# A change to a kernel

A Trainium2 kernel in Tile for eight cores. Each change is traced through the code before it is run; then its result is given, and at the end why.

## The inputs

From the reference program:

~~~python
kernel_name = 'mk_adj_resnorm_d4_adj_r2_82d9f9'
~~~

The reference program's inputs, by name, type and shape, before any split over the cores:

~~~text
x: bfloat16 [4096, 64]
adj: bfloat16 [4096, 4096]
L0_gnn_weight: bfloat16 [64, 64]
L0_gnn_bias: bfloat16 [64]
L1_gnn_W1: bfloat16 [64, 64]
L1_gnn_wih1: bfloat16 [192, 64]
L1_gnn_whh1: bfloat16 [192, 64]
L1_gnn_bih1: bfloat16 [192]
L1_gnn_bhh1: bfloat16 [192]
L1_gnn_W2: bfloat16 [64, 64]
L1_gnn_wih2: bfloat16 [192, 64]
L1_gnn_whh2: bfloat16 [192, 64]
L1_gnn_bih2: bfloat16 [192]
L1_gnn_bhh2: bfloat16 [192]
L2_gnn_W: bfloat16 [64, 64]
L3_gnn_W: bfloat16 [64, 128]
~~~

## The kernel

This version passes the check below.

~~~python
import ml_dtypes
import numpy as np
import concourse.bass as bass
import concourse.tile as tile
from concourse import mybir
DT = mybir.dt
ALU = mybir.AluOpType
AF = mybir.ActivationFunctionType
AX = mybir.AxisListType
ET = mybir.EngineType
NB = 8
CUT = 100.0
EPS = 1e-5
def input_shard_spec():
    return {"adj": (("core_a", "core_b", "hbm"), None)}
def kernel(tc, ins, outs):
    nc = tc.nc
    bf, f32, i16 = DT.bfloat16, DT.float32, DT.int16
    x, adj = ins["x"], ins["adj"]
    out = outs[0]
    pe = nc.tensor
    eye = np.eye(128, dtype=np.float32)
    tri = np.zeros((128, 128), dtype=np.float32)
    for p in range(128):
        tri[p, :p] = -128.0
    cen = np.kron(np.eye(2), np.eye(64) - 1.0 / 64.0).astype(np.float32)
    consts_np = np.concatenate(
        [eye, tri, np.full((128, 128), -128.0, np.float32), -128.0 * eye, cen], axis=1
    ).astype(ml_dtypes.bfloat16)
    consts_d = nc.inline_tensor(consts_np, name="consts_np")
    with (
        tc.sbuf_pool(name="big", bufs=1) as big,
        tc.sbuf_pool(name="l0", bufs=3) as l0,
        tc.sbuf_pool(name="lw", bufs=2) as lw,
        tc.psum_pool(name="ps", bufs=1) as psp,
    ):
        banks = [psp.tile([128, 512], f32, name=f"bank{i}") for i in range(8)]
        consts = big.tile([128, 640], bf, name="consts")
        nc.scalar.dma_start(out=consts[:], in_=consts_d[:])
        ident = consts[:, 0:128]
        triw = consts[:, 128:256]
        onesw = consts[:, 256:384]
        m128 = consts[:, 384:512]
        cenw = consts[:, 512:640]
        xall = big.tile([128, NB, 256], bf, name="xall")
        adjr = [big.tile([128, 4, 512], bf, name=f"adjr{a}") for a in range(NB)]
        adjv = adj[:, :].rearrange("(p q) c -> p q c", q=4)
        sync_order = tc.manual_schedule(engines={ET.SP})
        sync_order.__enter__()
        for a in reversed(range(NB)):
            nc.sync.dma_start(out=adjr[a][:], in_=adjv[:, :, 512 * a : 512 * a + 512])
            if a == NB - 2:
                nc.sync.dma_start(out=xall[:], in_=x[:, :].rearrange("(a p t) f -> p a (t f)", a=NB, p=128))
        xown = big.tile([128, 4, 64], bf, name="xown")
        pid = nc.gpsimd.partition_id()
        nc.gpsimd.dma_start(
            out=xown[:], in_=x[bass.ds(pid * 512, 512), :].rearrange("(p t) f -> p t f", t=4)
        )
        zt = big.tile([128, 512], bf, name="zt")
        nc.vector.memset(zt[:], 0.0)
        ones64 = big.tile([128, 64], bf, name="ones64")
        nc.vector.memset(ones64[:], 1.0)
        ones2 = big.tile([2, 128], bf, name="ones2")
        nc.vector.memset(ones2[:], 1.0)
        epst = big.tile([128, 1], f32, name="epst")
        nc.vector.memset(epst[:], EPS)
        gath = [[big.tile([128, NB, 128], bf, name=f"gath{k}{c}") for c in range(2)] for k in range(5)]
        adjT = [big.tile([128, 4, 512], bf, name=f"adjT{a}") for a in range(NB)]
        def bd_load(name, n, src):
            t = big.tile([128, n, 128], bf, name=name)
            nc.gpsimd.memset(t[:], 0.0)
            for h in range(2):
                s = slice(64 * h, 64 * h + 64)
                nc.sync.dma_start(out=t[s, :, s], in_=src)
            return t
        one = lambda w: w[:, :].unsqueeze(1)
        w0 = bd_load("w0", 1, one(ins["L0_gnn_weight"]))
        b0 = big.tile([128, 1], bf, name="b0")
        for h in range(2):
            nc.sync.dma_start(
                out=b0[64 * h : 64 * h + 64, :], in_=ins["L0_gnn_bias"][:].rearrange("(f o) -> f o", o=1)
            )
        gru_in = []
        for k in (1, 2):
            wd = bd_load(f"W{k}", 1, one(ins[f"L1_gnn_W{k}"]))
            wih = bd_load(f"wih{k}", 3, ins[f"L1_gnn_wih{k}"][:, :].rearrange("(g o) f -> o g f", g=3))
            whh = bd_load(f"whh{k}", 3, ins[f"L1_gnn_whh{k}"][:, :].rearrange("(g o) f -> o g f", g=3))
            bt = big.tile([2, 4, 2, 64], bf, name=f"bt{k}")
            nc.gpsimd.memset(bt[:], 0.0)
            bi = ins[f"L1_gnn_bih{k}"][:].rearrange("(o g f) -> o g f", o=1, g=3)
            bh = ins[f"L1_gnn_bhh{k}"][:].rearrange("(o g f) -> o g f", o=1, g=3)
            for h in range(2):
                nc.sync.dma_start(out=bt[0:1, 0:3, h, :], in_=bi)
                nc.sync.dma_start(out=bt[1:2, 0:2, h, :], in_=bh[:, 0:2, :])
                nc.sync.dma_start(out=bt[1:2, 3, h, :], in_=bh[:, 2, :])
            gru_in.append((wd, wih, whh, bt))
        w2 = bd_load("w2", 1, one(ins["L2_gnn_W"]))
        w3 = bd_load("w3", 2, ins["L3_gnn_W"][:, :].rearrange("o (s f) -> o s f", s=2))
        sync_order.__exit__(None, None, None)
        def bview(i, n):
            return banks[i][:].bitcast(bf)[:, 0:n]
        def mm(o, lhsT, rhs, start, stop):
            pe.matmul(o, lhsT=lhsT, rhs=rhs, start=start, stop=stop, skip_group_check=True)
        w02T = big.tile([128, 256], bf, name="w02T")
        w02c = big.tile([128, 256], bf, name="w02c")
        w0c, w2c = w02c[:, 0:128], w02c[:, 128:256]
        w3c = big.tile([128, 2, 128], bf, name="w3c")
        gru = []
        prep = []
        def prep_a():
            ps = bview(6, 256)
            pe.transpose(ps[:, 0:128], w0[:, 0, :], ident)
            pe.transpose(ps[:, 128:256], w2[:, 0, :], ident)
            nc.vector.tensor_copy(w02T[:], ps)
        def prep_b():
            ps = banks[7][:, 0:256]
            mm(ps[:, 0:128], w02T[:, 0:128], cenw, True, True)
            mm(ps[:, 128:256], w02T[:, 128:256], cenw, True, True)
            nc.vector.tensor_copy(w02c[:], ps)
        def prep_c():
            ps = banks[6][:, 0:256]
            mm(ps[:, 0:128], w3[:, 0, :], cenw, True, True)
            mm(ps[:, 128:256], w3[:, 1, :], cenw, True, True)
            nc.vector.tensor_tensor(w3c[:, 0, :], ps[:, 0:128], cenw, op=ALU.add)
            nc.vector.tensor_copy(w3c[:, 1, :], ps[:, 128:256])
        prep += [prep_a, prep_b, prep_c]
        for k in range(2):
            wd, wih, whh, bt = gru_in[k]
            wihT = big.tile([128, 384], bf, name=f"wihT{k}")
            wh = big.tile([128, 3, 128], bf, name=f"wh{k}")
            WT = big.tile([128, 128], bf, name=f"WT{k}")
            wi = big.tile([128, 3, 128], bf, name=f"wi{k}")
            gru.append((wi, wh, bt))
            def p1(wih=wih, wihT=wihT):
                ps = bview(7, 384)
                for g in range(3):
                    pe.transpose(ps[:, 128 * g : 128 * g + 128], wih[:, g, :], ident)
                nc.vector.tensor_copy(wihT[:], ps)
            def p2(whh=whh, wh=wh):
                ps = bview(6, 384)
                for g in range(3):
                    pe.transpose(ps[:, 128 * g : 128 * g + 128], whh[:, g, :], ident)
                nc.scalar.copy(wh[:].rearrange("p g o -> p (g o)"), ps)
            def p3(wd=wd, WT=WT):
                ps = bview(7, 128)
                pe.transpose(ps, wd[:, 0, :], ident)
                nc.vector.tensor_copy(WT[:], ps)
            def p4(WT=WT, wihT=wihT, wi=wi):
                ps = banks[6][:, 0:384]
                mm(ps, WT[:], wihT[:], True, True)
                nc.scalar.copy(wi[:].rearrange("p g o -> p (g o)"), ps)
            prep += [p1, p2, p3, p4]
        vl0 = l0.tile([128, 512], bf, name="vl")
        nc.gpsimd.memset(vl0[:], 0.0)
        nc.gpsimd.memset(vl0[0:1, :], -CUT)
        vl = {0: vl0}
        M, S2, V, W, G = {}, {}, {}, {}, {}
        agg0 = banks[5][:, 0:256]
        def tr(k, t):
            a = NB - 1 - k
            i = (2 * k + t // 2) % 3
            if t == 0:
                M[k] = l0.tile([128, 4, 512], bf, name="m")
                S2[k] = l0.tile([128, 2, 512], bf, name="s2")
                V[k] = l0.tile([128, 512], bf, name="v")
                W[k] = l0.tile([128, 4, 512], i16, name="w")
            pt = bview(i, 1024).rearrange("p (t n) -> p t n", t=2)
            for q in range(4):
                o = 256 * (q % 2) + 128 * (q // 2)
                pe.transpose(pt[:, t % 2, o : o + 128], adjr[a][:, q, t::4], ident)
            if t % 2 == 1:
                dst = adjT[a][:, t - 1 : t + 1, :]
                if t == 3 and (k == 0 or k % 4 == 3):
                    nc.vector.tensor_copy(dst, pt)
                else:
                    nc.scalar.copy(dst, pt)
        def mask(k, tp):
            a = NB - 1 - k
            m = M[k]
            nc.vector.tensor_scalar(
                m[:, 2 * tp : 2 * tp + 2, :], adjT[a][:, 2 * tp : 2 * tp + 2, :], 0.0, None, op0=ALU.not_equal
            )
            nc.vector.tensor_tensor(S2[k][:, tp, :], m[:, 2 * tp, :], m[:, 2 * tp + 1, :], op=ALU.add)
            if tp == 1:
                eng = nc.vector if k == 0 else nc.gpsimd
                eng.tensor_tensor(V[k][:], S2[k][:, 0, :], S2[k][:, 1, :], op=ALU.add)
                if k < NB - 1:
                    vl[k + 1] = l0.tile([128, 512], bf, name="vl")
                    nc.gpsimd.tensor_tensor(vl[k + 1][:], vl[k][:], V[k][:], op=ALU.add)
        def chain(k, s):
            t = 3 - s
            ch = banks[3 + k % 2][:]
            if s == 0:
                mm(ch, onesw, vl[k][:], True, False)
                mm(ch, triw, V[k][:], False, True)
            else:
                mm(ch, m128, M[k][:, t + 1, :], False, True)
            if t != 0:
                G[k, t] = l0.tile([128, 512], i16, name="g")
                nc.scalar.activation(G[k, t][:], ch, AF.Relu)
            else:
                nc.vector.scalar_tensor_tensor(W[k][:, t, :], ch, 0.0, M[k][:, t, :], op0=ALU.max, op1=ALU.mult)
        def gate(k, s):
            t = 3 - s
            if t != 0:
                nc.vector.tensor_tensor(
                    W[k][:, t, :].bitcast(bf), G[k, t][:].bitcast(bf), M[k][:, t, :], op=ALU.mult
                )
        def agg(k, s):
            t, a = 3 - s, NB - 1 - k
            for h in range(2):
                mm(
                    agg0[64 * h : 64 * h + 64, :], xall[:, a, 64 * t : 64 * t + 64],
                    W[k][:, t, 256 * h : 256 * h + 256].bitcast(bf),
                    k == 0 and s == 0, k == NB - 1 and s == 3,
                )
        order = {ET.PE, ET.Activation, ET.DVE}
        with tc.manual_schedule(engines=order):
            for _ in range(5):
                mm(banks[7][:], zt[:, 0:128], zt[:], True, True)
            for t in range(4):
                tr(0, t)
            mask(0, 0)
            mask(0, 1)
            for t in range(4):
                tr(1, t)
            mask(1, 0)
            steps = {}
            for k in range(NB):
                for s in range(4):
                    steps[4 * k + (k % 2) + 2 * s] = (k, s)
            for u in range(39):
                if u - 2 in steps:
                    agg(*steps[u - 2])
                if u in steps:
                    chain(*steps[u])
                if u - 1 in steps:
                    gate(*steps[u - 1])
                kk, t = u // 4 + 2, u % 4
                if kk < NB:
                    tr(kk, t)
                if t == 0 and kk - 1 < NB:
                    mask(kk - 1, 1)
                if t == 3 and kk < NB:
                    mask(kk, 0)
                if u >= 26 and prep:
                    prep.pop(0)()
            while prep:
                prep.pop(0)()
        PN, TF, GT, AG = (4, 6), (4, 6), (2, 3), (0, 1)
        DPS = 7
        cs = [slice(0, 128), slice(128, 256)]
        with (
            tc.collective(
                replica_groups=[list(range(8))], shared_outs=[g[:] for gg in gath for g in gg], sems=10
            ) as cc,
            tc.manual_schedule(engines={ET.PE}),
        ):
            pairs = [(a, t) for a in range(NB) for t in range(4)]
            left = list(pairs)
            def fill(n):
                for _ in range(n):
                    if left:
                        a, t = left.pop(0)
                        for h in range(2):
                            mm(
                                banks[DPS][64 * h : 64 * h + 64, 0:256], ones64[:],
                                adjT[a][:, t, 256 * h : 256 * h + 256], (a, t) == (0, 0), not left,
                            )
                    else:
                        mm(banks[5][:, 0:256], zt[:, 0:128], zt[:, 0:256], True, True)
            def pn(c):
                return banks[PN[c]][:, 0:128]
            def tf(c, i=0):
                return banks[TF[c]][:].bitcast(bf)[:, 512 + 128 * i : 640 + 128 * i]
            def gt(c, i):
                return banks[GT[c]][:, 128 * i : 128 * i + 128]
            def ag(c):
                return banks[AG[c]][:, 0:128]
            def to_feat(node, c, dst, i=0, eng=None):
                pe.transpose(tf(c, i), node, ident)
                nc.scalar.copy(dst, tf(c, i))
            def layer_norm(c, outs_):
                ss = lw.tile([128, 2], f32, name=f"ss{c}")
                for h in range(2):
                    sq = lw.tile([128, 64], bf, name=f"sq{c}{h}")
                    v = pn(c)[:, 64 * h : 64 * h + 64]
                    nc.scalar.activation(sq[:], v, AF.Square, accum_out=ss[:, h : h + 1])
                sd = lw.tile([128, 2], f32, name=f"sd{c}")
                nc.scalar.activation(sd[:], ss[:], AF.Sqrt, bias=epst[:], scale=1.0 / 64.0)
                rs = lw.tile([128, 2], f32, name=f"rs{c}")
                nc.vector.reciprocal(rs[:], sd[:])
                pv = pn(c).rearrange("p (h f) -> p h f", h=2)
                for o, ex in outs_:
                    sc = rs
                    if ex is not None:
                        sc = lw.tile([128, 2], f32, name=f"rse{c}")
                        nc.vector.tensor_tensor(sc[:], rs[:], ex, op=ALU.mult)
                    nc.vector.tensor_tensor(
                        o.rearrange("p (h f) -> p h f", h=2), pv,
                        sc[:].unsqueeze(2).to_broadcast([128, 2, 64]), op=ALU.mult,
                    )
            def send(k, c, payload):
                cc.remote_dma_broadcast_einops(
                    gath[k][c][:], payload, remote_sem=cc.sems[2 * k + c], repeat="R p f -> S p R f"
                )
            def recv(k):
                for c in range(2):
                    cc.wait_inc(cc.sems[2 * k + c], 16, acquire=[gath[k][c][:]])
            def spmm(k, p, c, start, stop):
                for a in range(NB):
                    for t in range(2):
                        for h in range(2):
                            mm(
                                ag(c)[64 * h : 64 * h + 64, :], gath[k][p][:, a, 64 * t : 64 * t + 64],
                                adjT[a][:, 2 * p + t, 256 * h + 128 * c : 256 * h + 128 * c + 128],
                                start and (a, t) == (0, 0), stop and (a, t) == (NB - 1, 1),
                            )
            def node(name):
                return big.tile([128, 2, 128], bf, name=name)
            def feat(name):
                return big.tile([128, 256], bf, name=name)
            xoT = feat("xoT")
            xown2 = xown[:].rearrange("p (c h) f -> p c (h f)", c=2)
            for c in range(2):
                pe.transpose(tf(c), xown2[:, c, :], ident)
                nc.vector.tensor_scalar(xoT[:, cs[c]], tf(c), b0[:], None, op0=ALU.add)
            agg0s = feat("agg0s")
            for c in range(2):
                (nc.scalar.mul if c else nc.vector.tensor_scalar_mul)(
                    agg0s[:, cs[c]], agg0[:, cs[c]], float(2.0 ** (127 - CUT))
                )
            x1, x1T = node("x1"), feat("x1T")
            for c in range(2):
                mm(pn(c), xoT[:, cs[c]], cenw, True, False)
                mm(pn(c), agg0s[:, cs[c]], w0c, False, True)
            for c in range(2):
                layer_norm(c, [(x1[:, c, :], None)])
                send(0, c, x1[:, c, :])
            recv(0)
            fill(9)
            for c in range(2):
                to_feat(x1[:, c, :], c, x1T[:, cs[c]])
            def gru_pre(k, c, hT):
                wi, wh, bt = gru[k]
                for i in range(4):
                    mm(gt(c, i), bt[:, i, :, :].rearrange("o h f -> o (h f)"), ones2[:], i == 0, False)
                    if i != 2:
                        mm(gt(c, i), wh[:, min(i, 2), :], hT[:, cs[c]], False, i == 3)
            def gru_post(k, c, hT):
                wi, wh, bt = gru[k]
                ags = lw.tile([128, 128], bf, name=f"ags{c}")
                nc.vector.tensor_copy(ags[:], ag(c))
                for i in (0, 2, 1):
                    mm(gt(c, i), wi[:, i, :], ags[:], False, True)
                r = lw.tile([128, 128], f32, name=f"r{c}")
                nc.scalar.activation(r[:], gt(c, 0), AF.Sigmoid)
                z = lw.tile([128, 128], bf, name=f"z{c}")
                nc.scalar.activation(z[:], gt(c, 1), AF.Sigmoid)
                omz = lw.tile([128, 128], bf, name=f"omz{c}")
                nc.scalar.activation(omz[:], gt(c, 1), AF.Sigmoid, scale=-1.0)
                t1 = lw.tile([128, 128], f32, name=f"t1{c}")
                nc.vector.tensor_tensor(t1[:], r[:], gt(c, 3), op=ALU.mult)
                t2 = lw.tile([128, 128], f32, name=f"t2{c}")
                nc.vector.tensor_tensor(t2[:], t1[:], gt(c, 2), op=ALU.add)
                zx = lw.tile([128, 128], bf, name=f"zx{c}")
                nc.vector.tensor_tensor(zx[:], z[:], hT[:, cs[c]], op=ALU.mult)
                n = lw.tile([128, 128], bf, name=f"n{c}")
                nc.scalar.activation(n[:], t2[:], AF.Tanh)
                t3 = lw.tile([128, 128], bf, name=f"t3{c}")
                nc.vector.tensor_tensor(t3[:], omz[:], n[:], op=ALU.mult)
                return t3, zx
            for c in range(2):
                gru_pre(0, c, x1T)
            fill(7)
            for c in range(2):
                spmm(0, 0, c, True, False)
            spmm(0, 1, 0, False, True)
            tz = [gru_post(0, 0, x1T)]
            spmm(0, 1, 1, False, True)
            tz.append(gru_post(0, 1, x1T))
            fill(4)
            h1, h1T = node("h1"), feat("h1T")
            for c in range(2):
                t3, zx = tz[c]
                mm(pn(c), zx[:], ident, True, False)
                mm(pn(c), t3[:], ident, False, True)
                nc.vector.tensor_scalar(h1[:, c, :], pn(c), 0.0, None, op0=ALU.max)
                send(1, c, h1[:, c, :])
                fill(4)
            recv(1)
            for c in range(2):
                to_feat(h1[:, c, :], c, h1T[:, cs[c]])
            for c in range(2):
                gru_pre(1, c, h1T)
            fill(len(left))
            deg = big.tile([128, 256], f32, name="deg")
            rdeg = big.tile([128, 256], f32, name="rdeg")
            dcl = big.tile([128, 256], f32, name="dcl")
            dsq = big.tile([128, 256], f32, name="dsq")
            dinv = big.tile([128, 256], f32, name="dinv")
            dinvb = big.tile([128, 256], bf, name="dinvb")
            nc.vector.tensor_scalar(deg[:], banks[DPS][:, 0:256], 1.0, None, op0=ALU.add)
            for c in range(2):
                nc.vector.reciprocal(rdeg[:, cs[c]], deg[:, cs[c]])
            nc.vector.tensor_scalar(dcl[:], rdeg[:], 0.0, 1e35, op0=ALU.max, op1=ALU.min)
            nc.scalar.activation(dsq[:], dcl[:], AF.Sqrt)
            nc.vector.scalar_tensor_tensor(dinv[:], deg[:], 0.0, dsq[:], op0=ALU.is_gt, op1=ALU.mult)
            nc.vector.tensor_copy(dinvb[:], dinv[:])
            dnode = big.tile([128, 2, 2], f32, name="dnode")
            for c in range(2):
                spmm(1, 0, c, True, False)
            spmm(1, 1, 0, False, True)
            for c in range(2):
                pe.transpose(tf(c, 1), dinvb[:, cs[c]], ident)
                nc.vector.tensor_copy(dnode[:, c, :], tf(c, 1).rearrange("p (h f) -> p h f", h=2)[:, :, 0])
            tz = [gru_post(1, 0, h1T)]
            spmm(1, 1, 1, False, True)
            tz.append(gru_post(1, 1, h1T))
            x2, y2, x2T, y2T = node("x2"), node("y2"), feat("x2T"), feat("y2T")
            for c in range(2):
                mm(pn(c), x1T[:, cs[c]], cenw, True, False)
            fill(4)
            for c in range(2):
                t3, zx = tz[c]
                hp = lw.tile([128, 128], bf, name=f"hp{c}")
                nc.vector.tensor_tensor(hp[:], t3[:], zx[:], op=ALU.add)
                hr = lw.tile([128, 128], bf, name=f"hr{c}")
                nc.vector.tensor_scalar(hr[:], hp[:], 0.0, None, op0=ALU.max)
                mm(pn(c), hr[:], cenw, False, True)
                fill(2)
            for c in range(2):
                layer_norm(c, [(y2[:, c, :], dnode[:, c, :]), (x2[:, c, :], None)])
                send(2, c, y2[:, c, :])
            recv(2)
            fill(4)
            for c in range(2):
                to_feat(y2[:, c, :], c, y2T[:, cs[c]])
                to_feat(x2[:, c, :], c, x2T[:, cs[c]], i=1)
            fill(6)
            def tail(k, scale, w):
                for c in range(2):
                    spmm(k, 0, c, k != 2, False)
                for c in range(2):
                    spmm(k, 1, c, False, True)
                    ags = lw.tile([128, 128], bf, name=f"ags{c}")
                    nc.vector.tensor_tensor(ags[:], ag(c), scale[:, cs[c]], op=ALU.mult)
                    if c == 0:
                        a0 = ags
                    else:
                        fill(1)
                    if c == 1:
                        mm(pn(0), a0[:], w, False, True)
                        fill(2)
                        mm(pn(1), ags[:], w, False, True)
                fill(6)
            for c in range(2):
                mm(ag(c), ident, y2T[:, cs[c]], True, False)
                mm(pn(c), x2T[:, cs[c]], cenw, True, False)
            tail(2, dinv, w2c)
            x3, x3T = node("x3"), feat("x3T")
            for c in range(2):
                layer_norm(c, [(x3[:, c, :], None)])
                send(3, c, x3[:, c, :])
            recv(3)
            for c in range(2):
                to_feat(x3[:, c, :], c, x3T[:, cs[c]])
            for c in range(2):
                mm(pn(c), x3T[:, cs[c]], w3c[:, 0, :], True, False)
            fill(8)
            tail(3, rdeg, w3c[:, 1, :])
            x4 = node("x4")
            for c in range(2):
                layer_norm(c, [(x4[:, c, :], None)])
                send(4, c, x4[:, c, :])
            recv(4)
            outv = out[:, :].rearrange("(a p c h) f -> c p a (h f)", a=NB, p=128, c=2)
            for c in range(2):
                (nc.scalar if c else nc.sync).dma_start(out=outv[c], in_=gath[4][c][:])
~~~

## The check

Each version is built for the chip and then run in the instruction-level simulator with its race detector on. The run must end, and the outputs must be finite and agree with the reference within bounds. A version can fail by a data race, a semaphore race, a deadlock, NaN or inf, wrong values, a read of memory that it has not written, or a refusal by the build. The simulator fills memory that was never written with NaN and refuses most reads of bytes that still belong to an earlier tile. Tile gives a tile its slot at its first write; tiles of one tag take their slots in the order in which the code first writes them, while other ready work may be reordered; a deadlock over slots is found when the kernel is built. The race detector takes semaphore waits and drains, with what follows from them, as order. Queue order serves between TensorE's matmuls and transposes, except in the row-tile case below; on another engine it does not order a compute instruction's write after an earlier compute instruction's read, whatever the distance. It also counts as data races, when nothing orders them, two engines on one PSUM bank and 32-partition quadrant, reads included; two matmuls from different row tiles of one tiling mode into one bank and quadrant; and two Pool instructions in which different Q7 cores both read or both write the same 16 partitions, the cores being counted from each operand's start partition. A wait on an engine's compute instruction covers its earlier compute instructions. Most reads of SBUF or PSUM bytes last written under another tensor's name are refused, padding included.

## Change 1, to the kernel above

~~~diff
--- before.py
+++ after.py
@@ -24,8 +24,11 @@
     for p in range(128):
         tri[p, :p] = -128.0
     cen = np.kron(np.eye(2), np.eye(64) - 1.0 / 64.0).astype(np.float32)
+    sel = np.zeros((128, 512), dtype=np.float32)
+    for row, slot in ((0, 0), (1, 1), (2, 2), (3, 0), (4, 1), (5, 3)):
+        sel[row, 128 * slot : 128 * slot + 128] = 1.0
     consts_np = np.concatenate(
-        [eye, tri, np.full((128, 128), -128.0, np.float32), -128.0 * eye, cen], axis=1
+        [eye, tri, np.full((128, 128), -128.0, np.float32), -128.0 * eye, cen, sel], axis=1
     ).astype(ml_dtypes.bfloat16)
     consts_d = nc.inline_tensor(consts_np, name="consts_np")
     with (
@@ -35,22 +38,27 @@
         tc.psum_pool(name="ps", bufs=1) as psp,
     ):
         banks = [psp.tile([128, 512], f32, name=f"bank{i}") for i in range(8)]
-        consts = big.tile([128, 640], bf, name="consts")
-        nc.scalar.dma_start(out=consts[:], in_=consts_d[:])
+        consts = big.tile([128, 1152], bf, name="consts")
         ident = consts[:, 0:128]
         triw = consts[:, 128:256]
         onesw = consts[:, 256:384]
         m128 = consts[:, 384:512]
         cenw = consts[:, 512:640]
+        selw = consts[:, 640:1152]
+        nc.scalar.preload_act_table(AF.Abs_reciprocal_sqrt)
         xall = big.tile([128, NB, 256], bf, name="xall")
         adjr = [big.tile([128, 4, 512], bf, name=f"adjr{a}") for a in range(NB)]
         adjv = adj[:, :].rearrange("(p q) c -> p q c", q=4)
         sync_order = tc.manual_schedule(engines={ET.SP})
         sync_order.__enter__()
-        for a in reversed(range(NB)):
+        nc.sync.dma_start(out=consts[:, 0:512], in_=consts_d[:, 0:512])
+        def load_adj(a):
             nc.sync.dma_start(out=adjr[a][:], in_=adjv[:, :, 512 * a : 512 * a + 512])
-            if a == NB - 2:
-                nc.sync.dma_start(out=xall[:], in_=x[:, :].rearrange("(a p t) f -> p a (t f)", a=NB, p=128))
+        load_adj(7)
+        load_adj(6)
+        nc.sync.dma_start(out=consts[:, 512:1152], in_=consts_d[:, 512:1152])
+        nc.sync.dma_start(out=xall[:], in_=x[:, :].rearrange("(a p t) f -> p a (t f)", a=NB, p=128))
+        load_adj(5)
         xown = big.tile([128, 4, 64], bf, name="xown")
         pid = nc.gpsimd.partition_id()
         nc.gpsimd.dma_start(
@@ -60,8 +68,6 @@
         nc.vector.memset(zt[:], 0.0)
         ones64 = big.tile([128, 64], bf, name="ones64")
         nc.vector.memset(ones64[:], 1.0)
-        ones2 = big.tile([2, 128], bf, name="ones2")
-        nc.vector.memset(ones2[:], 1.0)
         epst = big.tile([128, 1], f32, name="epst")
         nc.vector.memset(epst[:], EPS)
         gath = [[big.tile([128, NB, 128], bf, name=f"gath{k}{c}") for c in range(2)] for k in range(5)]
@@ -75,27 +81,33 @@
             return t
         one = lambda w: w[:, :].unsqueeze(1)
         w0 = bd_load("w0", 1, one(ins["L0_gnn_weight"]))
-        b0 = big.tile([128, 1], bf, name="b0")
+        w2 = bd_load("w2", 1, one(ins["L2_gnn_W"]))
+        load_adj(4)
+        w3 = bd_load("w3", 2, ins["L3_gnn_W"][:, :].rearrange("o (s f) -> o s f", s=2))
+        b0 = big.tile([128, 1], f32, name="b0")
+        b0r = big.tile([128, 1], bf, name="b0r")
         for h in range(2):
             nc.sync.dma_start(
-                out=b0[64 * h : 64 * h + 64, :], in_=ins["L0_gnn_bias"][:].rearrange("(f o) -> f o", o=1)
+                out=b0r[64 * h : 64 * h + 64, :], in_=ins["L0_gnn_bias"][:].rearrange("(f o) -> f o", o=1)
             )
+        nc.gpsimd.tensor_copy(b0[:], b0r[:])
+        load_adj(3)
         gru_in = []
         for k in (1, 2):
-            wd = bd_load(f"W{k}", 1, one(ins[f"L1_gnn_W{k}"]))
             wih = bd_load(f"wih{k}", 3, ins[f"L1_gnn_wih{k}"][:, :].rearrange("(g o) f -> o g f", g=3))
             whh = bd_load(f"whh{k}", 3, ins[f"L1_gnn_whh{k}"][:, :].rearrange("(g o) f -> o g f", g=3))
-            bt = big.tile([2, 4, 2, 64], bf, name=f"bt{k}")
+            load_adj(4 - 2 * k)
+            wd = bd_load(f"W{k}", 1, one(ins[f"L1_gnn_W{k}"]))
+            bt = big.tile([128, 2, 64], bf, name=f"bt{k}")
             nc.gpsimd.memset(bt[:], 0.0)
-            bi = ins[f"L1_gnn_bih{k}"][:].rearrange("(o g f) -> o g f", o=1, g=3)
-            bh = ins[f"L1_gnn_bhh{k}"][:].rearrange("(o g f) -> o g f", o=1, g=3)
-            for h in range(2):
-                nc.sync.dma_start(out=bt[0:1, 0:3, h, :], in_=bi)
-                nc.sync.dma_start(out=bt[1:2, 0:2, h, :], in_=bh[:, 0:2, :])
-                nc.sync.dma_start(out=bt[1:2, 3, h, :], in_=bh[:, 2, :])
+            for i, nm in ((0, "bih"), (3, "bhh")):
+                for h in range(2):
+                    nc.sync.dma_start(
+                        out=bt[i : i + 3, h, :], in_=ins[f"L1_gnn_{nm}{k}"][:].rearrange("(g f) -> g f", g=3)
+                    )
+            if k == 1:
+                load_adj(1)
             gru_in.append((wd, wih, whh, bt))
-        w2 = bd_load("w2", 1, one(ins["L2_gnn_W"]))
-        w3 = bd_load("w3", 2, ins["L3_gnn_W"][:, :].rearrange("o (s f) -> o s f", s=2))
         sync_order.__exit__(None, None, None)
         def bview(i, n):
             return banks[i][:].bitcast(bf)[:, 0:n]
@@ -108,7 +120,7 @@
         gru = []
         prep = []
         def prep_a():
-            ps = bview(6, 256)
+            ps = bview(7, 256)
             pe.transpose(ps[:, 0:128], w0[:, 0, :], ident)
             pe.transpose(ps[:, 128:256], w2[:, 0, :], ident)
             nc.vector.tensor_copy(w02T[:], ps)
@@ -118,7 +130,7 @@
             mm(ps[:, 128:256], w02T[:, 128:256], cenw, True, True)
             nc.vector.tensor_copy(w02c[:], ps)
         def prep_c():
-            ps = banks[6][:, 0:256]
+            ps = banks[7][:, 0:256]
             mm(ps[:, 0:128], w3[:, 0, :], cenw, True, True)
             mm(ps[:, 128:256], w3[:, 1, :], cenw, True, True)
             nc.vector.tensor_tensor(w3c[:, 0, :], ps[:, 0:128], cenw, op=ALU.add)
@@ -137,7 +149,7 @@
                     pe.transpose(ps[:, 128 * g : 128 * g + 128], wih[:, g, :], ident)
                 nc.vector.tensor_copy(wihT[:], ps)
             def p2(whh=whh, wh=wh):
-                ps = bview(6, 384)
+                ps = bview(7, 384)
                 for g in range(3):
                     pe.transpose(ps[:, 128 * g : 128 * g + 128], whh[:, g, :], ident)
                 nc.scalar.copy(wh[:].rearrange("p g o -> p (g o)"), ps)
@@ -146,7 +158,7 @@
                 pe.transpose(ps, wd[:, 0, :], ident)
                 nc.vector.tensor_copy(WT[:], ps)
             def p4(WT=WT, wihT=wihT, wi=wi):
-                ps = banks[6][:, 0:384]
+                ps = banks[7][:, 0:384]
                 mm(ps, WT[:], wihT[:], True, True)
                 nc.scalar.copy(wi[:].rearrange("p g o -> p (g o)"), ps)
             prep += [p1, p2, p3, p4]
@@ -170,7 +182,7 @@
                 pe.transpose(pt[:, t % 2, o : o + 128], adjr[a][:, q, t::4], ident)
             if t % 2 == 1:
                 dst = adjT[a][:, t - 1 : t + 1, :]
-                if t == 3 and (k == 0 or k % 4 == 3):
+                if t == 3 and k % 2 == 0:
                     nc.vector.tensor_copy(dst, pt)
                 else:
                     nc.scalar.copy(dst, pt)
@@ -182,38 +194,42 @@
             )
             nc.vector.tensor_tensor(S2[k][:, tp, :], m[:, 2 * tp, :], m[:, 2 * tp + 1, :], op=ALU.add)
             if tp == 1:
-                eng = nc.vector if k == 0 else nc.gpsimd
+                eng = nc.vector if k in (0, NB - 1) else nc.gpsimd
                 eng.tensor_tensor(V[k][:], S2[k][:, 0, :], S2[k][:, 1, :], op=ALU.add)
                 if k < NB - 1:
                     vl[k + 1] = l0.tile([128, 512], bf, name="vl")
                     nc.gpsimd.tensor_tensor(vl[k + 1][:], vl[k][:], V[k][:], op=ALU.add)
-        def chain(k, s):
-            t = 3 - s
-            ch = banks[3 + k % 2][:]
-            if s == 0:
+        def chain(k, t, bank, base):
+            ch = banks[bank][:]
+            if base:
                 mm(ch, onesw, vl[k][:], True, False)
                 mm(ch, triw, V[k][:], False, True)
+                if t == 1:
+                    mm(ch, m128, S2[k][:, 1, :], False, True)
             else:
                 mm(ch, m128, M[k][:, t + 1, :], False, True)
             if t != 0:
                 G[k, t] = l0.tile([128, 512], i16, name="g")
                 nc.scalar.activation(G[k, t][:], ch, AF.Relu)
-            else:
-                nc.vector.scalar_tensor_tensor(W[k][:, t, :], ch, 0.0, M[k][:, t, :], op0=ALU.max, op1=ALU.mult)
-        def gate(k, s):
-            t = 3 - s
+        def gate(k, t, bank):
             if t != 0:
                 nc.vector.tensor_tensor(
                     W[k][:, t, :].bitcast(bf), G[k, t][:].bitcast(bf), M[k][:, t, :], op=ALU.mult
                 )
-        def agg(k, s):
-            t, a = 3 - s, NB - 1 - k
-            for h in range(2):
-                mm(
-                    agg0[64 * h : 64 * h + 64, :], xall[:, a, 64 * t : 64 * t + 64],
-                    W[k][:, t, 256 * h : 256 * h + 256].bitcast(bf),
-                    k == 0 and s == 0, k == NB - 1 and s == 3,
+            else:
+                nc.vector.scalar_tensor_tensor(
+                    W[k][:, t, :], banks[bank][:], 0.0, M[k][:, t, :], op0=ALU.max, op1=ALU.mult
                 )
+        def agg(k):
+            a = NB - 1 - k
+            for t in reversed(range(4)):
+                for h in range(2):
+                    mm(
+                        agg0[64 * h : 64 * h + 64, :], xall[:, a, 64 * t : 64 * t + 64],
+                        W[k][:, t, 256 * h : 256 * h + 256].bitcast(bf),
+                        k == 0 and t == 3, k == NB - 1 and t == 0,
+                    )
+        CH = (3, 4, 6)
         order = {ET.PE, ET.Activation, ET.DVE}
         with tc.manual_schedule(engines=order):
             for _ in range(5):
@@ -226,16 +242,32 @@
                 tr(1, t)
             mask(1, 0)
             steps = {}
-            for k in range(NB):
-                for s in range(4):
-                    steps[4 * k + (k % 2) + 2 * s] = (k, s)
-            for u in range(39):
-                if u - 2 in steps:
-                    agg(*steps[u - 2])
-                if u in steps:
-                    chain(*steps[u])
-                if u - 1 in steps:
-                    gate(*steps[u - 1])
+            for k in range(6):
+                for i in range(4):
+                    steps[4 * k + 3 * i] = [(k, 3 - i, CH[k % 3], i == 0)]
+            b6, b7 = (3, 1), (4, 2)
+            for u, st in (
+                (24, [(6, 3, b6[0], True)]),
+                (25, [(6, 1, b6[1], True)]),
+                (27, [(6, 2, b6[0], False)]),
+                (28, [(6, 0, b6[1], False), (7, 3, b7[0], True)]),
+                (29, [(7, 1, b7[1], True)]),
+                (30, [(7, 2, b7[0], False)]),
+                (31, [(7, 0, b7[1], False)]),
+            ):
+                steps[u] = steps.get(u, []) + st
+            late = {u: [] for u in range(40)}
+            for u, st in steps.items():
+                for k, t, bank, base in st:
+                    late[u + (1 if t == 0 or u >= 24 else 2)].append((k, t, bank))
+            aggs = {4 * k + 12: k for k in range(5)} | {31: 5, 32: 6, 33: 7}
+            for u in range(34):
+                for st in steps.get(u, []):
+                    chain(*st)
+                for st in late[u]:
+                    gate(*st)
+                if u in aggs:
+                    agg(aggs[u])
                 kk, t = u // 4 + 2, u % 4
                 if kk < NB:
                     tr(kk, t)
@@ -243,10 +275,8 @@
                     mask(kk - 1, 1)
                 if t == 3 and kk < NB:
                     mask(kk, 0)
-                if u >= 26 and prep:
+                if u >= 19 and prep:
                     prep.pop(0)()
-            while prep:
-                prep.pop(0)()
         PN, TF, GT, AG = (4, 6), (4, 6), (2, 3), (0, 1)
         DPS = 7
         cs = [slice(0, 128), slice(128, 256)]
@@ -286,10 +316,8 @@
                     sq = lw.tile([128, 64], bf, name=f"sq{c}{h}")
                     v = pn(c)[:, 64 * h : 64 * h + 64]
                     nc.scalar.activation(sq[:], v, AF.Square, accum_out=ss[:, h : h + 1])
-                sd = lw.tile([128, 2], f32, name=f"sd{c}")
-                nc.scalar.activation(sd[:], ss[:], AF.Sqrt, bias=epst[:], scale=1.0 / 64.0)
                 rs = lw.tile([128, 2], f32, name=f"rs{c}")
-                nc.vector.reciprocal(rs[:], sd[:])
+                nc.scalar.activation(rs[:], ss[:], AF.Abs_reciprocal_sqrt, bias=epst[:], scale=1.0 / 64.0)
                 pv = pn(c).rearrange("p (h f) -> p h f", h=2)
                 for o, ex in outs_:
                     sc = rs
@@ -307,8 +335,8 @@
             def recv(k):
                 for c in range(2):
                     cc.wait_inc(cc.sems[2 * k + c], 16, acquire=[gath[k][c][:]])
-            def spmm(k, p, c, start, stop):
-                for a in range(NB):
+            def spmm(k, p, c, start, stop, part=range(NB)):
+                for a in part:
                     for t in range(2):
                         for h in range(2):
                             mm(
@@ -338,19 +366,20 @@
                 layer_norm(c, [(x1[:, c, :], None)])
                 send(0, c, x1[:, c, :])
             recv(0)
-            fill(9)
+            fill(6)
             for c in range(2):
                 to_feat(x1[:, c, :], c, x1T[:, cs[c]])
             def gru_pre(k, c, hT):
                 wi, wh, bt = gru[k]
-                for i in range(4):
-                    mm(gt(c, i), bt[:, i, :, :].rearrange("o h f -> o (h f)"), ones2[:], i == 0, False)
-                    if i != 2:
-                        mm(gt(c, i), wh[:, min(i, 2), :], hT[:, cs[c]], False, i == 3)
-            def gru_post(k, c, hT):
-                wi, wh, bt = gru[k]
+                mm(banks[GT[c]][:], bt[:].rearrange("o h f -> o (h f)"), selw, True, False)
+                for i in (0, 1, 3):
+                    mm(gt(c, i), wh[:, min(i, 2), :], hT[:, cs[c]], False, i == 3)
+            def evac(c):
                 ags = lw.tile([128, 128], bf, name=f"ags{c}")
                 nc.vector.tensor_copy(ags[:], ag(c))
+                return ags
+            def gru_post(k, c, hT, ags):
+                wi, wh, bt = gru[k]
                 for i in (0, 2, 1):
                     mm(gt(c, i), wi[:, i, :], ags[:], False, True)
                 r = lw.tile([128, 128], f32, name=f"r{c}")
@@ -372,13 +401,15 @@
                 return t3, zx
             for c in range(2):
                 gru_pre(0, c, x1T)
-            fill(7)
+            fill(4)
             for c in range(2):
                 spmm(0, 0, c, True, False)
             spmm(0, 1, 0, False, True)
-            tz = [gru_post(0, 0, x1T)]
-            spmm(0, 1, 1, False, True)
-            tz.append(gru_post(0, 1, x1T))
+            ags = evac(0)
+            spmm(0, 1, 1, False, False, range(0, 5))
+            tz = [gru_post(0, 0, x1T, ags)]
+            spmm(0, 1, 1, False, True, range(5, NB))
+            tz.append(gru_post(0, 1, x1T, evac(1)))
             fill(4)
             h1, h1T = node("h1"), feat("h1T")
             for c in range(2):
@@ -403,8 +434,8 @@
             nc.vector.tensor_scalar(deg[:], banks[DPS][:, 0:256], 1.0, None, op0=ALU.add)
             for c in range(2):
                 nc.vector.reciprocal(rdeg[:, cs[c]], deg[:, cs[c]])
-            nc.vector.tensor_scalar(dcl[:], rdeg[:], 0.0, 1e35, op0=ALU.max, op1=ALU.min)
-            nc.scalar.activation(dsq[:], dcl[:], AF.Sqrt)
+            nc.vector.tensor_scalar(dcl[:], deg[:], 1e-35, None, op0=ALU.max)
+            nc.scalar.activation(dsq[:], dcl[:], AF.Abs_reciprocal_sqrt)
             nc.vector.scalar_tensor_tensor(dinv[:], deg[:], 0.0, dsq[:], op0=ALU.is_gt, op1=ALU.mult)
             nc.vector.tensor_copy(dinvb[:], dinv[:])
             dnode = big.tile([128, 2, 2], f32, name="dnode")
@@ -414,9 +445,11 @@
             for c in range(2):
                 pe.transpose(tf(c, 1), dinvb[:, cs[c]], ident)
                 nc.vector.tensor_copy(dnode[:, c, :], tf(c, 1).rearrange("p (h f) -> p h f", h=2)[:, :, 0])
-            tz = [gru_post(1, 0, h1T)]
-            spmm(1, 1, 1, False, True)
-            tz.append(gru_post(1, 1, h1T))
+            ags = evac(0)
+            spmm(1, 1, 1, False, False, range(0, 5))
+            tz = [gru_post(1, 0, h1T, ags)]
+            spmm(1, 1, 1, False, True, range(5, NB))
+            tz.append(gru_post(1, 1, h1T, evac(1)))
             x2, y2, x2T, y2T = node("x2"), node("y2"), feat("x2T"), feat("y2T")
             for c in range(2):
                 mm(pn(c), x1T[:, cs[c]], cenw, True, False)
@@ -441,18 +474,15 @@
             def tail(k, scale, w):
                 for c in range(2):
                     spmm(k, 0, c, k != 2, False)
-                for c in range(2):
-                    spmm(k, 1, c, False, True)
-                    ags = lw.tile([128, 128], bf, name=f"ags{c}")
-                    nc.vector.tensor_tensor(ags[:], ag(c), scale[:, cs[c]], op=ALU.mult)
-                    if c == 0:
-                        a0 = ags
-                    else:
-                        fill(1)
-                    if c == 1:
-                        mm(pn(0), a0[:], w, False, True)
-                        fill(2)
-                        mm(pn(1), ags[:], w, False, True)
+                a = [lw.tile([128, 128], bf, name=f"ags{c}") for c in range(2)]
+                spmm(k, 1, 0, False, True)
+                nc.vector.tensor_tensor(a[0][:], ag(0), scale[:, cs[0]], op=ALU.mult)
+                spmm(k, 1, 1, False, False, range(0, 5))
+                mm(pn(0), a[0][:], w, False, True)
+                spmm(k, 1, 1, False, True, range(5, NB))
+                nc.vector.tensor_tensor(a[1][:], ag(1), scale[:, cs[1]], op=ALU.mult)
+                fill(2)
+                mm(pn(1), a[1][:], w, False, True)
                 fill(6)
             for c in range(2):
                 mm(ag(c), ident, y2T[:, cs[c]], True, False)
~~~

### Trace

1. Hunks, in order.
- `sel`: a [128, 512] selector is appended to the inline constants, so the width is 1152.
- `consts` grows to 1152 columns, `selw` is added, the load moves to SP in two pieces, and `preload_act_table` is added.
- The adjacency loads become `load_adj(a)` calls interleaved with the weight loads. `ones2` is removed.
- `b0` becomes f32, filled by a Pool copy from `b0r`. `bt` becomes [128, 2, 64].
- The prep work all uses bank 7. The odd-t copy in `tr` alternates by k parity.
- `V[7]` is computed on DVE. `chain`, `gate` and `agg` get new signatures, over banks 3, 4 and 6.
- The step table changes: stride 3 within one k, a `late` table for gates, and an `aggs` table. Prep starts at u = 19.
- `layer_norm` and `dsq` use `Abs_reciprocal_sqrt`.
- `spmm` gains `part`. `gru_pre`, `evac`, `gru_post` and `tail` are reordered.

2. Constants. 640 + 512 = 1152 columns, and the slices 0:512 and 512:1152 cover all of them. `ident`, `triw`, `onesw` and `m128` lie in the first piece, `cenw` and `selw` in the second. Every read is of a written column under the name `consts`. Growth is 1024 bytes per partition; each `bt` shrinks from 1024 to 256 bytes and `ones2` is gone, so space hardly moves.

3. Loads. The calls give a = 7, 6, 5, 4, 3, then `4 - 2 * k` = 2 for k = 1, `load_adj(1)`, and 0 for k = 2. Does any block go unloaded? All eight are present, each once.

4. Biases. `bt[0:3]` takes bih and `bt[3:6]` takes bhh; the remaining rows come from the memset. The rows of `sel` send 0, 1, 2 to slots 0, 1, 2 and 3, 4, 5 to slots 0, 1, 3. That matches the old layout: r and z get both biases, slot 2 gets the input n bias, slot 3 the hidden n bias. The matmul is [128, 128] by [128, 512] into one full bank with start True, which leaves the later accumulations valid. `b0` is written by a Pool copy between SBUF tiles, legal for that engine.

5. Prep list. 3 + 2 × 4 = 11 closures, popped from u = 19 to u = 29. The loop ends at u = 33, so dropping the `while prep` loop loses nothing. Bank 7 is reused serially in PE order, with Tile ordering each evacuation.

6. Chain contents. For k < 6, `4 * k + 3 * i` gives k = 0 at u = 0, 3, 6, 9; k = 1 at 4, 7, 10, 13; k = 5 at 20, 23, 26, 29. Banks: k = 0 in bank 3, k = 3 in bank 3 from u = 12, after the k = 0 gate at u = 10. For k = 6, bank 3 holds t = 3 then 2, and bank 4 starts at t = 1 with the base plus m128 times `S2[:, 1]`, which is M2 + M3, then t = 0. The values are right. The k = 3 chain in bank 3 ends at u = 21 with its gate at 22, before u = 24. Bank 4 held k = 4, at 16, 19, 22, 25.

7. Question from that last number: step 25 holds both (4, 0, bank 4) and (6, 1, bank 4, base). Steps are listed per u: at u = 25 the k = 4 entry comes first, then the k = 6 chain starts in bank 4 before `late[26]` gates (4, 0). CH[4 % 3] = CH[1] = 4, but b6 is (3, 1). Correction: `b6[1]` is bank 1, not 4, so step 6 misnamed it. k = 6 uses banks 3 and 1, and k = 7 uses banks 4 and 2. Banks 1 and 2 also serve `tr` through i = (2k + t//2) % 3, but `tr(7, 3)` is at u = 23, before u = 25. No bank is overwritten early.

8. Slots in `l0`. `tc.sbuf_pool(name="l0", bufs=3)` lies between hunks and is unchanged, so tag `m` has three slots. `M[k]` takes its slot at its first write, the not_equal in `mask(k, 0)`. For k ≥ 2 that is at t == 3 with kk = k, so u = 4(k − 2) + 3 = 4k − 5. Hence M[0], M[1] are written before the loop, M[2] at u = 3 and M[3] at u = 7.

9. Does M[0] finish by u = 7? The old table put k = 0 at 0, 2, 4, 6, with the last read of M[0] by the t = 0 `scalar_tensor_tensor` at u = 6, before the mask at u = 7. For k = 1 the last was at 11, and `mask(4, 0)` came at the end of that same u = 11. The old order fitted three slots exactly.

10. New table for k = 0: t = 3 at u = 0, t = 2 at 3, t = 1 at 6, t = 0 at 9. Gates go to `late[u + (1 if t == 0 or u >= 24 else 2)]`: t = 3 at 2, t = 2 at 5, t = 1 at 8, t = 0 at 10. The gate at u = 8 reads `M[0][:, 1, :]`, PE at u = 9 reads the same slice in `chain`, and the gate at u = 10 reads `M[0][:, 0, :]`.

11. `mask(3, 0)` at u = 7 is DVE's next write to tag `m`, the fourth tile, needing M[0]'s slot. M[0] is released only after all its accessors, among them DVE's gates at u = 8 and u = 10. `tc.manual_schedule(engines=order)` with ET.DVE in `order` fixes DVE to code order, so those gates cannot move ahead of the mask. The mask waits for a gate queued behind it: a cycle. M[1] and M[2] are also alive (k = 1 is last gated at u = 14), so no other slot is free.

12. Other tags. V[3] is written at u = 8 while V[0] is last read at u = 0. S2[3] at u = 7 reuses S2[0], last read when V[0] is formed. W[3] is first written at u = 14, after `agg(0)` at u = 12. vl[3] at u = 4 follows chain base 0. G has at most a few in flight, each gated in order. Only `m` closes a cycle.

13. Remaining changes. `evac` and the split `spmm` ranges 0–4 and 5–7 keep stop at a = 7 and the start flags. `dcl` = max(deg, 1e-35) followed by the reciprocal root keeps dinv finite, with deg ≤ 0 masked. The Trainium skill does not describe the accuracy of `Abs_reciprocal_sqrt`; that could only matter once the kernel is built.

14. Weighing. The slot cycle on tag `m` at u = 7 does not depend on timing and is met while Tile allocates slots, before any simulation. No earlier operand refusal appears in the printed lines. The forecast is a deadlock found at the build: `mask(3, 0)` needs the slot of M[0], which DVE reads only later in its fixed order.

Verdict before the run: it deadlocks (chance of passing: 4 in 100).

### Result

The version deadlocked.

~~~text
concourse.bass_interp.DeadlockException: Deadlock detected!
Tile m_335 (needed by I-370, InstTensorScalarPtr from kernel.py::192) is waiting for a slot of tag 'm' (without tag= or offset=, a tile's tag is its name) of pool 'l0' (bufs=3); all of that tag's slots are held by m_241, m_270, m_298.
Tile g_398 (needed by I-399, InstActivation from kernel.py::213) is waiting for a slot of tag 'g' (without tag= or offset=, a tile's tag is its name) of pool 'l0' (bufs=3); all of that tag's slots are held by g_355, g_363, g_374.
If the tiles on a line above must be live at the same time, raise bufs= for their tag or give some of them another tag.
Core 0, ins I-371, InstTensorTensor from kernel.py::195 deadlocked waiting for instruction I-370, InstTensorScalarPtr from kernel.py::192 to complete in instruction I-371
Core 0, ins I-376, InstTensorTensor from kernel.py::216 deadlocked waiting for instruction I-371, InstTensorTensor from kernel.py::195 to start in instruction I-376
Core 0, ins I-385, InstTensorScalarPtr from kernel.py::192 deadlocked waiting for instruction I-376, InstTensorTensor from kernel.py::216 to start in instruction I-385
Core 0, ins I-386, InstTensorTensor from kernel.py::195 deadlocked waiting for instruction I-385, InstTensorScalarPtr from kernel.py::192 to complete in instruction I-386
Core 0, ins I-387, InstTensorTensor from kernel.py::198 deadlocked waiting for instruction I-371, InstTensorTensor from kernel.py::195 to complete in instruction I-387
Core 0, ins I-387, InstTensorTensor from kernel.py::198 deadlocked waiting for instruction I-386, InstTensorTensor from kernel.py::195 to complete in instruction I-387
Core 0, ins I-389, InstTensorTensor from kernel.py::201 deadlocked waiting for instruction I-387, InstTensorTensor from kernel.py::198 to complete in instruction I-389
Core 0, ins I-391, InstTensorTensor from kernel.py::216 deadlocked waiting for instruction I-386, InstTensorTensor from kernel.py::195 to start in instruction I-391
[cut]
~~~

## Trying a fix

Step 11 found this: m_335 is M[3], held off by m_241, m_270 and m_298, with DVE's freeing gates behind I-370. The wait of g_398 follows from the blocked gates. M[k] ends at u = 4k + 10, so four slots suffice; a separate pool adds only one.

~~~diff
--- before.py
+++ after.py
@@ -35,4 +35,5 @@
         tc.sbuf_pool(name="big", bufs=1) as big,
         tc.sbuf_pool(name="l0", bufs=3) as l0,
+        tc.sbuf_pool(name="lm", bufs=4) as lm,
         tc.sbuf_pool(name="lw", bufs=2) as lw,
         tc.psum_pool(name="ps", bufs=1) as psp,
@@ -173,5 +174,5 @@
             i = (2 * k + t // 2) % 3
             if t == 0:
-                M[k] = l0.tile([128, 4, 512], bf, name="m")
+                M[k] = lm.tile([128, 4, 512], bf, name="m")
                 S2[k] = l0.tile([128, 2, 512], bf, name="s2")
                 V[k] = l0.tile([128, 512], bf, name="v")
~~~

With four slots M[k + 4] is first written at u = 4k + 11, after the last gate of M[k] at 4k + 10. Tags g, w, v, vl and s2 close with three, the irregular steps from u = 24 included. The pool adds 4096 bytes per partition to roughly 175 KB, which fits. What remains is a fault that the deadlock hid, chiefly the accuracy or support of Abs_reciprocal_sqrt. Chance of passing: 87 in 100.

The patched version passed the check.

The pass confirms that one more slot for tag `m` breaks the cycle and that `g` needs no more than its three; the patched version was not run on a chip. The patch cures the fault and keeps the stretched steps whole; it costs 4096 bytes per partition. "M[k] ends at u = 4k + 10" holds for k < 6; `M[6]` and `M[7]` end at u = 29 and 32, and their slots are not reused.

## Why change 1 failed

The rule comes from Tile's slot handling: a tile's slot is free for the next tile of its tag only after all its accessors, so where one engine in fixed order does both, the last read must stand before the write that takes the slot. Before the change, steps 2 apart ended the use of `M[0]` at u = 6, before the mask at u = 7. Steps 3 apart outgrew three slots.

On a chip. The build stops while the instructions are being ordered, so no program exists and nothing reaches a chip.

The trace in hindsight. Steps 8 to 11 decided it: the first write of `M[3]`, the late gates of `M[0]`, and DVE held to code order.

Step 6 is false where it says "bank 4 starts at t = 1 with the base": `b6` is `(3, 1)`, so that chain uses bank 1. Step 7 opens with the same slip, "(6, 1, bank 4, base)", and then corrects it. Step 1 is also inexact in three places: the chains run over banks 1 and 2 as well as 3, 4 and 6, the stride of 3 within one k holds only for k < 6, and only the t == 3 copy in `tr` alternates by k parity, while the t == 1 copy always runs on the Scalar engine. Neither touches the verdict.

Step 12's "G has at most a few in flight" gives no count; recounted in code order, the maximum is three, which fits. The trace did not foresee the stalled `g` line, a follow-on rather than a second cause, as the pass with three `g` slots shows. That pass also settles for this check the doubt about `Abs_reciprocal_sqrt` accuracy in step 13, and the bank handovers of steps 6 and 7.

To carry over. When a software-pipelined schedule is stretched under a fixed engine order, recount for each tag the step of a tile's last read against the first write `bufs` tiles later; if that read, or anything it waits for on any engine, is queued behind the write on the write's own engine, and no other slot of the tag can come free first, the slots deadlock.
